# A change to a kernel

A Trainium2 kernel in raw Bass. Each change is traced through the code before it is run; then its result is given, and at the end why.

## The inputs

From the reference program:

~~~python
kernel_name = 'mk_gps_d1_gnn_r8_5834b6'
~~~

The reference program's inputs, by name, type and shape:

~~~text
x: float32 [6250, 256]
src: int32 [106250]
dst: int32 [106250]
L0_gnn_ln_w: float32 [256]
L0_gnn_ln_b: float32 [256]
L0_gnn_W1: float32 [256, 512]
L0_gnn_att_src1: float32 [8, 64]
L0_gnn_att_dst1: float32 [8, 64]
L0_gnn_b1: float32 [512]
L0_gnn_W2: float32 [512, 256]
L0_gnn_att_src2: float32 [1, 256]
L0_gnn_att_dst2: float32 [1, 256]
L0_gnn_b2: float32 [256]
L0_mix_t: float32 [4]
L0_mix_w_qkv: float32 [256, 384]
L0_mix_mem_kv: float32 [2, 4, 32, 4]
L0_mix_w_out: float32 [128, 256]
L0_mix_b_out: float32 [256]
L0_mix_g_out: float32 [256]
L0_mix_g_pre: float32 [256]
L0_ffn_gate_w: float32 [256, 8]
L0_ffn_gate_b: float32 [8]
L0_ffn_w1: float32 [8, 256, 1024]
L0_ffn_b1: float32 [8, 1024]
L0_ffn_w2: float32 [8, 1024, 256]
L0_ffn_b2: float32 [8, 256]
~~~

## The kernel

This version passes the check below. Parts that the changes do not touch are left out, as marked.

~~~python
from contextlib import ExitStack
import math
import concourse.bass as bass
from concourse import mybir
F32 = mybir.dt.float32
I32 = mybir.dt.int32
BF16 = mybir.dt.bfloat16
ALU = mybir.AluOpType
ACT = mybir.ActivationFunctionType
X = mybir.AxisListType.X
RMAX = bass.bass_isa.ReduceOp.max
IndexOn = bass.IndirectOffsetOnAxis
P = 128
N, D = 6250, 256
# ... lines 15 to 17 left out
E = 106250
GROUP = 2 * P
GROUPS = -(-E // GROUP)
CROSS = TILES - 1
STEPS = GROUPS + CROSS
# ... lines 23 to 30 stand in the diff
ROW1 = 2 * HALF
ROW2 = D + 2
# ... lines 33 to 39 left out
EXPERTS, FF = 8, 1024
# ... lines 41 to 45 left out
def tiles(eng, first, last, unroll):
    whole = (last - first) // unroll
    if whole > 1:
        with eng.Fori(0, whole) as i:
            for u in range(unroll):
                yield i * unroll + (first + u), (first + u) % unroll
    else:
        whole = 0
    for s in range(first + whole * unroll, last):
        yield s, s % unroll
def turns(eng, first, last, ring):
    whole = (last - first) // ring
    with eng.Fori(0, whole) as i:
        for u in range(ring):
            yield i * ring + (first + u), (first + u) % ring, i + (first + u) // ring
    for s in range(first + whole * ring, last):
        yield s, s % ring, s // ring
# ... lines 63 to 74 stand in the diff
    def at(self, base):
        self.base, self.n = base, 0
    def link(self, ins):
        self.n += 1
        ins.then_inc(self.sem, 1)
        self.eng.wait_ge(self.sem, self.base + self.n)
    def closed(self, per_step):
        assert self.n == per_step, self.n
def carver(arena):
    taken = [0]
    def place(name, shape):
        n = math.prod(shape[1:])
        part = arena[:, taken[0]:taken[0] + n]
# ... lines 88 to 95 left out
def gps_program(nc, x, src, dst, ln_w, ln_b, W1, att_s1, att_d1, b1, W2, att_s2, att_d2, b2,
# ... lines 97 to 99 left out
    with root:
# ... lines 101 to 111 left out
        def allocator(stack):
            def sb(name, shape, dt=F32):
                return stack.enter_context(nc.sbuf_tensor(name, shape, dt))
            def sem(name):
                taken.append(nc.alloc_semaphore(name=name))
# ... lines 117 to 119 left out
        PS = root.enter_context(nc.psum_tensor("PS", [P, 8, 512], F32))
# ... lines 121 to 125 left out
        SRC = sb("SRC", [P, SLOTS], I32)
        DST = sb("DST", [P, SLOTS])
        TK = sb("TK", [1, STEPS], I32)
# ... lines 129 to 145 left out
        weights = sb("weights", [P, 8 * FF + 2 * D + 2 * FF // P])
# ... lines 147 to 149 left out
        dev.update(c1=c1, c2=c2, w1=w1, w2=w2)
# ... lines 151 to 164 left out
def front(nc, allocator, dev):
    PS, ident, iota_row, ones, mean, rstd, unit, SRC, DST, TK, AD1 = (dev[k] for k in (
# ... lines 167 to 170 left out
    whole = TILES - 1
    with ExitStack() as st:
# ... lines 173 to 188 left out
        tile_i = sb("tile_i", [1, 2 * GROUPS], I32)
# ... lines 190 to 213 left out
        def _(sp):
# ... lines 215 to 223 left out
            sp.dma_start(xt[0:LAST, whole, :], x[whole * P:N, :]).then_inc(x_in[-1], 16)
# ... lines 225 to 229 left out
            sp.dma_start(SE[:, :, :], src.rearrange("(k p) n -> p k n", p=PG)).then_inc(edges_in, 16)
            sp.dma_start(DE[:, :, :], dst.rearrange("(k p) n -> p k n", p=PG)).then_inc(edges_in, 16)
# ... lines 232 to 237 left out
        def _(pool):
            pool.memset(xt[:, whole, :], 0.0).then_inc(blanked, 1)
# ... lines 240 to 289 left out
        def _(pe):
# ... lines 291 to 313 left out
            def across():
                pe.wait_ge(edge_copied, KT)
                for j, part in enumerate((SFV, DFV)):
                    pe.transpose(PS[:, 6, j * CROSS:(j + 1) * CROSS], part[:, :], ident[0:CROSS, 0:CROSS])
                pe.transpose(PS[0:1, 7, 0:CROSS], tile_v[:, :], ident[0:CROSS, 0:CROSS]).then_inc(edge_turned, 1)
# ... lines 319 to 327 left out
            for t in range(TILES):
# ... lines 329 to 331 left out
                if t == 5:
                    pe.wait_ge(tiles_ready, 1)
                    pe.matmul(PS[:, 6, :], ones[0:1, :], tile_f[:, 0:512], start=True, stop=True)
                    pe.matmul(PS[:, 7, 0:2 * GROUPS - 512], ones[0:1, :], tile_f[:, 512:], start=True, stop=True).then_inc(tiles_spread, 1)
# ... lines 336 to 342 left out
        def _(dve):
# ... lines 344 to 392 left out
            def ends():
# ... lines 394 to 400 stand in the diff
                                             ALU.is_le, ALU.add, accum_out=slot_f[:, :]))
# ... lines 402 to 408 left out
            def edges_to_float(k):
# ... lines 410 to 417 left out
                if k == KT - 1:
# ... lines 419 to 421 left out
                    edge_.link(dve.tensor_scalar(DFV[:, :], DFV[:, :], first_v[:, :], None, ALU.subtract))
# ... lines 423 to 437 stand in the diff
                    own_.link(dve.tensor_scalar(b1m[:, :], b1c[:, :], -1.0, None, ALU.add))
                own_.link(dve.tensor_tensor(prod[:, 0:D], W2A[:, k, 1:1 + D], att2[:, j, :], ALU.mult))
                at = j * (D + 1)
                own_.link(dve.tensor_reduce(W2A[:, k, at:at + 1], prod[:, 0:D], X, ALU.add))
# ... lines 442 to 499 left out
def rounds(t, u, ring=2):
# ... lines 501 to 503 left out
class Layer:
    def __init__(self, heads, row, wide, banks, logit_cols):
        self.heads = heads
        self.row = row
        self.wide = wide
        self.banks = banks
        self.logit_cols = logit_cols
LAYER1 = Layer(H1, ROW1, ROW1, 2, [256 + a * HALF + j for a in range(2) for j in range(4)])
LAYER2 = Layer(1, ROW2, D + 1, 1, [0])
def walk(nc, allocator, dev, layer, table, AD, ADM, SELF, ACC, arena=None):
    PS, ident, iota_row, ones, SRC, DST, TK = (dev[k] for k in (
# ... lines 515 to 517 left out
    B = 4
    NB = SLOTS // B
    RING = 6
    assert SLOTS % B == 0
    with ExitStack() as st:
# ... lines 523 to 526 left out
        S = place(tag + "S", [P, RING, B, P])
# ... lines 528 to 541 left out
        summed = sem(tag + "summed")
# ... lines 543 to 585 left out
        def tile_of(eng, k):
            return eng.value_load(TK[0:1, bass.ds(k, 1)], min_val=0, max_val=TILES - 1)
        def tiles_of(eng, n):
# ... lines 589 to 598 stand in the diff
            fetch(0, 0)
            for n in range(1, RING):
                fetch(n, n)
            pool.wait_ge(flag_ready, 1)
            with pool.If(pool.value_load(wide[0:1, 0:1], min_val=0, max_val=1) > 0):
                for s, _ in tiles(pool, 0, SLOTS, 1):
                    pool.wait_ge(xused, s + 1)
# ... lines 606 to 615 stand in the diff
                act.activation(idx[:, r, :], SRC[:, bass.ds(n * B, B)], ACT.Copy).then_inc(staged, 1)
            def copy_turned(n, r):
                act.wait_ge(turned, n + 1)
                if not isinstance(n, int) or n > 1:
# ... lines 620 to 628 left out
            def scale_last(n, r):
                if H == 8:
                    act.wait_ge(weighed, n + 1)
                    for h in range(H):
                        at, w = h // 4 * HALF + h % 4 * C1, h // 4 * HALF + 4 * C1 + h % 4
# ... lines 634 to 642 left out
            with act.If(act.value_load(wide[0:1, 0:1], min_val=0, max_val=1) > 0):
                act.activation(xidx[:, :], SRC[:, 0:1], ACT.Copy).then_inc(xstaged, 1)
                for s, _ in tiles(act, 1, SLOTS, 1):
                    act.wait_ge(xfetched, 16 * s)
                    act.activation(xidx[:, :], SRC[:, bass.ds(s, 1)], ACT.Copy).then_inc(xstaged, 1)
# ... lines 648 to 655 left out
            def step(n, r):
                scale_last(n + 1, (r + 1) % RING)
                weigh(n + 2, (r + 2) % RING)
                copy_turned(n + 3, (r + 3) % RING)
            for n, r, q in turns(act, 0, NB - RING, RING):
                act.wait_ge(fetched[r], filled(q))
                stage(n + RING, r)
                step(n, r)
            for n in range(NB - RING, NB - 3):
                step(n, n % RING)
            scale_last(NB - 2, (NB - 2) % RING)
            weigh(NB - 1, (NB - 1) % RING)
            scale_last(NB - 1, (NB - 1) % RING)
        @block.tensor
        def _(pe):
            def turn(n, r):
                pe.wait_ge(hot, n + 1)
                if not isinstance(n, int) or n > 1:
                    pe.wait_ge(st_ready, n - 1)
                out = PS[:, 4 + r % 2, :].bitcast(BF16)
                for b in range(B):
# ... lines 677 to 688 stand in the diff
                                             parts[:, i, bass.ds(at, 1), :].rearrange("p a b -> p (a b)"), start=i == 0, stop=i == 2)
                last.then_inc(spread, 1)
            def sum_up(n, r, k, j, slots):
                pe.wait_ge(scaled, 2 * n + slots[0] // 2 + 1)
                if H == 8 and B - 1 in slots:
                    pe.wait_ge(act_scaled, n + 1)
                if not isinstance(n, int) or k > 1:
                    pe.wait_ge(merged, k)
                for b in slots:
                    for a in range(layer.banks):
                        if H == 8:
                            lhsT, rhs = S[:, r, b, :], G[:, r, b, a * HALF:(a + 1) * HALF]
                        else:
# ... lines 702 to 712 stand in the diff
            pe.wait_ge(ext_ready, 1)
            pe.transpose(PS[0:2 * H, 6, 0:P], ext[:, :], ident[:, :]).then_inc(ext_turned, 1)
# ... lines 715 to 717 left out
            with pe.If(pe.value_load(wide[0:1, 0:1], min_val=0, max_val=1) > 0):
                for s, _ in tiles(pe, 0, SLOTS, 1):
# ... lines 720 to 724 left out
                    last.then_inc(spread_out, 1)
            pe.wait_ge(ident_ready, 1)
# ... lines 727 to 741 stand in the diff
        @block.vector
        def _(dve):
            def one_hot(n, r, slots=range(B)):
                for b in slots:
                    last = dve.tensor_scalar(S[:, r, b, :], iota_row[:, :], DST[:, bass.ds(n * B + b, 1)], None, ALU.is_equal)
                if B - 1 in slots:
# ... lines 748 to 770 left out
            def scale(n, r, j):
                dve.wait_ge(weighed, n + 1)
                for b in (2 * j, 2 * j + 1)[:1 if H == 8 and j == 1 else 2]:
# ... lines 774 to 777 left out
                    else:
                        last = dve.tensor_scalar(SW[:, r % 2, b, :], iota_row[:, :], DST[:, bass.ds(n * B + b, 1)],
                                                 PW[:, r, b, :], ALU.is_equal, ALU.mult)
                last.then_inc(scaled, 1)
            def merge(k, j):
                t = tile_of(dve, k)
                dve.wait_ge(summed, k + 1)
                dve.wait_ge(merged, k + 1)
                if H == 8:
                    acc = ACC[:, bass.ds(t, 1), :].rearrange("p t (a c) -> p (t a) c", a=2)
                    dve.tensor_tensor(acc, acc, PS[:, 2 * j:2 * j + 2, 0:HALF], ALU.add).then_inc(merged, 1)
# ... lines 789 to 800 stand in the diff
                           (lambda b: one_hot(n + 4, (r + 4) % RING, (b,))) if hots else lambda b: None)
# ... lines 802 to 822 left out
            with dve.If(dve.value_load(wide[0:1, 0:1], min_val=0, max_val=1) > 0):
# ... lines 824 to 827 left out
                def largest(k, slots):
                    t = dve.value_load(TK[0:1, bass.ds(k, 1)], min_val=0, max_val=TILES - 1)
                    xown_.at(1 + slots[0] * per)
                    for s in slots:
                        dve.wait_ge(xfetched, 16 * s + 16)
                        xown_.link(dve.tensor_scalar(XS[:, :], iota_row[:, :], DST[:, bass.ds(s, 1)], None, ALU.is_equal))
                        xown_.link(dve.tensor_scalar(off[:, :], XS[:, :], 1.0, BIG, ALU.subtract, ALU.mult))
                        for h, c in enumerate(layer.logit_cols):
                            xown_.link(dve.tensor_scalar(diag[:, h, :], ident[:, :], XG[:, c:c + 1], None, ALU.mult))
                        dve.sem_inc(xused, 1)
                        dve.sem_inc(cols, 1)
                        dve.wait_ge(spread_out, s + 1)
                        if H == 8:
                            xown_.link(dve.tensor_reduce(mxs[:, :].rearrange("p (a b) -> p a b", a=2),
                                                         PS[:, 0:2, :].rearrange("p a (b e) -> p a b e", b=4), X, ALU.max))
                        else:
                            xown_.link(dve.tensor_reduce(mxs[:, :], PS[:, 0, 0:P], X, ALU.max))
# ... lines 845 to 854 stand in the diff
            bound_.link(dve.tensor_tensor(XZ[:, :, :], AD[:, :, 0:H], AD[:, :, H:2 * H], ALU.add))
# ... lines 856 to 864 left out
            logits(0, 0, 0)
# ... lines 866 to 909 stand in the diff
    at = first
    for stage, (start, items, every, depth) in MIX.items():
        for n in places(eng, at, start, 6):
            yield n, None, None, 0
        body = start + items * every
        for lo, hi in ((start, min(start + depth, body + depth)), (start + depth, body), (max(body, start + depth), body + depth)):
            for n in places(eng, lo, hi, 6 * every):
                m = n.base - start
                yield n, stage, At(n.loop, n.step // every, m // every), m % every
        at = body + depth
    for n in places(eng, at, last, 6):
        yield n, None, None, 0
def walk2(nc, allocator, dev, table, AD, ADM, SELF, ACC, XR, rings):
    PS, ident, iota_row, ones, SRC, DST, TK = (dev[k] for k in (
# ... lines 924 to 926 left out
    B = 4
    NB = SLOTS // B
    RING = 6
# ... lines 930 to 932 left out
    with ExitStack() as st:
# ... lines 934 to 937 left out
        S = place("w1_S", [P, HOT, B, P // 2]).bitcast(BF16)
# ... lines 939 to 946 left out
        staged, hot, turned, st_ready, spread, z_ready, weighed, scaled, summed, merged, own, ident_ready, split, parts_ready, released = (
            sem("w1_" + n) for n in ("staged", "hot", "turned", "st_ready", "spread", "z_ready", "weighed", "scaled", "summed", "merged",
# ... lines 949 to 991 left out
        b_exp, b_turned, b_ek, b_used = (sem("b_" + n) for n in ("exp", "turned", "ek", "used"))
# ... lines 993 to 1000 left out
        def tiles_of(eng, n):
            return [tile_of(eng, k) for k, _, _ in steps_of(n)]
# ... lines 1003 to 1009 left out
        def _(sp):
# ... lines 1011 to 1032 left out
                a, b = 7 * c, min(7 * c + 7, TILES - 1)
                sp.dma_start(XR[:, a:b, 0:D], x[a * P:b * P, :].rearrange("(t p) n -> p t n", p=P)).then_inc(xc_in[c], 16)
# ... lines 1035 to 1044 stand in the diff
            fetch(0, 0)
            for n in range(1, RING):
                fetch(n, n)
            pool.wait_ge(flag_ready, 1)
            with pool.If(pool.value_load(wide[0:1, 0:1], min_val=0, max_val=1) > 0):
                for s, _ in tiles(pool, 0, SLOTS, 1):
                    pool.wait_ge(xused, s + 1)
# ... lines 1052 to 1061 stand in the diff
                act.activation(idx[:, r, :], SRC[:, bass.ds(n * B, B)], ACT.Copy).then_inc(staged, 1)
            def copy_turned(n, r):
                act.wait_ge(turned, n + 1)
                if not isinstance(n, int) or n > 1:
# ... lines 1066 to 1070 left out
            def keys(a):
                def normal(t):
                    if t.among(TILES):
                        if t.fixed and t.base == 0:
                            act.wait_ge(prepared, 1)
                        act.wait_ge(xa_in[t.slot(6)], t.round(6) * 16 + 16)
# ... lines 1077 to 1079 left out
                        act.activation(YA[:, t.slot(2), :], XA[:, t.slot(6), :], ACT.Identity, bias=column(nmu, t.n), scale=column(unit, t.n)).then_inc(a_y, 1)
                def copy(t):
                    if t.among(TILES):
# ... lines 1083 to 1085 left out
                        act.activation(YTA[:, t.slot(2), :, :], PS[:, 1, 0:2 * P].rearrange("p (k q) -> p k q", k=2), ACT.Copy).then_inc(a_yt, 1)
# ... lines 1087 to 1095 left out
            def context(a):
# ... lines 1097 to 1106 left out
                def copy(g):
                    if g.among(PAIRS):
# ... lines 1109 to 1112 left out
                        act.activation(EK[0:rows, g.slot(2), 0:j, :], PS[0:rows, 1, 0:j * P].rearrange("p (j c) -> p j c", j=j), ACT.Copy).then_inc(b_ek, 1)
# ... lines 1114 to 1171 left out
            with act.If(act.value_load(wide[0:1, 0:1], min_val=0, max_val=1) > 0):
                act.activation(xidx[:, :], SRC[:, 0:1], ACT.Copy).then_inc(xstaged, 1)
                for s, _ in tiles(act, 1, SLOTS, 1):
                    act.wait_ge(xfetched, 16 * s)
                    act.activation(xidx[:, :], SRC[:, bass.ds(s, 1)], ACT.Copy).then_inc(xstaged, 1)
# ... lines 1177 to 1183 left out
            def step(n, r):
                weigh(n + 2, (r + 2) % RING)
                copy_turned(n + 3, (r + 3) % RING)
            for b, mixing, a, phase in schedule(act, 0, NB - RING):
                n, r = b.n, b.slot(RING)
                act.wait_ge(fetched[r], b.round(RING) * (16 * B) + 16 * B)
# ... lines 1190 to 1194 left out
                step(n, r)
                if mixing == "queries":
                    queries(a, phase)
            for n in range(NB - RING, NB - 3):
                step(n, n % RING)
            weigh(NB - 1, (NB - 1) % RING)
        @block.tensor
        def _(pe):
            def turn(n, r, h):
                pe.wait_ge(hot, n + 1)
                if not isinstance(n, int) or n > 1:
                    pe.wait_ge(st_ready, n - 1)
                out = PS[:, 4 + r % 2, :].bitcast(BF16)
# ... lines 1208 to 1219 stand in the diff
                                             parts[:, i, bass.ds(at, 1), :].rearrange("p a b -> p (a b)"), start=i == 0, stop=i == 2)
                last.then_inc(spread, 1)
            def sum_up(n, r, k, j, slots):
                pe.wait_ge(scaled, 2 * n + slots[0] // 2 + 1)
                if not isinstance(n, int) or k > 1:
                    pe.wait_ge(merged, k)
                for b in slots:
                    last = pe.matmul(PS[:, 2 * j, 0:W], SW[:, r % 2, b, :], G[:, r, b, 1:1 + W], start=b == slots[0], stop=b == slots[-1])
# ... lines 1228 to 1237 stand in the diff
                        pe.wait_ge(prepared, 2)
                    keys(a)
                elif mixing == "context":
                    context(a)
                for step_ in mine[len(mine) // 2:]:
                    sum_up(n, r, *step_)
            def keys(a):
                def turn_y(t):
                    if t.among(TILES):
                        pe.wait_ge(a_y, t.n + 1)
                        if not t.fixed or t.base > 0:
                            pe.wait_ge(a_yt, t.n)
                        for k in range(2):
                            last = pe.transpose(PS[:, 1, k * P:(k + 1) * P], YA[:, t.slot(2), k * P:(k + 1) * P], ident[:, :])
# ... lines 1252 to 1296 left out
            def queries(a, phase):
                def turn_q(t):
                    if t.among(TILES):
                        pe.wait_ge(c_qn, t.n + 1)
                        pe.wait_ge(c_yt, min(t.n + 3, TILES) if t.fixed else t.n + 3)
                        if not t.fixed or t.base > 0:
                            pe.wait_ge(c_qt, t.n)
                        pe.transpose(PS[:, 1, 2 * P:3 * P], q[:, t.slot(2), :], ident[:, :]).then_inc(c_qturned, 1)
# ... lines 1305 to 1314 left out
                def product_o(t):
                    if t.among(TILES):
                        pe.wait_ge(c_qt, t.n + 1)
                        pe.wait_ge(c_exp, min(t.n + 3, TILES) if t.fixed else t.n + 3)
# ... lines 1319 to 1333 left out
                if phase == 1:
                    turn_q(a.back(3))
                    turn_y(a)
                    product_o(a.back(4))
                    product_q(a.back(1))
# ... lines 1339 to 1343 left out
            with pe.If(pe.value_load(wide[0:1, 0:1], min_val=0, max_val=1) > 0):
                for s, _ in tiles(pe, 0, SLOTS, 1):
# ... lines 1346 to 1348 left out
            pe.wait_ge(ident_ready, 1)
# ... lines 1350 to 1358 stand in the diff
                if mixing == "fold":
# ... lines 1360 to 1366 stand in the diff
        @block.vector
        def _(dve):
            mix_ = Chain(dve, mix_own)
            def one_hot(n, h, slots=range(B)):
                for b in slots:
                    last = dve.tensor_scalar(S[:, h, b, :], iota_row[:, :], DST[:, bass.ds(n * B + b, 1)], None, ALU.is_equal)
                if B - 1 in slots:
# ... lines 1374 to 1390 left out
            def scale(n, r, j):
                dve.wait_ge(weighed, n + 1)
                for b in (2 * j, 2 * j + 1):
                    last = dve.tensor_scalar(SW[:, r % 2, b, :], iota_row[:, :], DST[:, bass.ds(n * B + b, 1)],
                                             PW[:, r, b, :], ALU.is_equal, ALU.mult)
                last.then_inc(scaled, 1)
            def merge(k, j):
                t = tile_of(dve, k)
                dve.wait_ge(summed, k + 1)
                dve.wait_ge(merged, k + 1)
                acc = ACC[:, bass.ds(t, 1), :].rearrange("p t c -> p (t c)")
                dve.tensor_tensor(acc, acc, PS[:, 2 * j, 0:W], ALU.add).then_inc(merged, 1)
            def step(b, hots=True, more=True):
# ... lines 1404 to 1412 stand in the diff
                           (lambda c: one_hot(n + 4, (b.slot(HOT) + 4) % HOT, (c,))) if hots else lambda c: None)
# ... lines 1414 to 1454 left out
            def queries(a, phase):
                def largest(t):
                    if t.among(TILES):
                        dve.wait_ge(c_q, t.n + 1)
                        dve.tensor_reduce(nqm[:, t.slot(2), :], PS[:, 3, 0:QK].rearrange("p (h d) -> p h d", h=MH), X, ALU.max,
                                          negate=True).then_inc(c_max, 1)
# ... lines 1461 to 1468 left out
                def inverse(t):
                    if t.base % 6 == 0 and t.among(TILES):
                        w = min(6, TILES - t.base) if t.fixed else 6
                        at = ss[:, bass.ds(t.n, w)]
                        dve.wait_ge(c_root, t.round(6) + 1)
# ... lines 1474 to 1511 left out
            with dve.If(dve.value_load(wide[0:1, 0:1], min_val=0, max_val=1) > 0):
# ... lines 1513 to 1515 left out
                def largest(k, slots):
                    t = dve.value_load(TK[0:1, bass.ds(k, 1)], min_val=0, max_val=TILES - 1)
                    xown_.at(1 + slots[0] * 5)
                    for s in slots:
                        dve.wait_ge(xfetched, 16 * s + 16)
                        xown_.link(dve.tensor_scalar(XS[:, :], iota_row[:, :], DST[:, bass.ds(s, 1)], None, ALU.is_equal))
                        xown_.link(dve.tensor_scalar(off[:, :], XS[:, :], 1.0, BIG, ALU.subtract, ALU.mult))
                        xown_.link(dve.tensor_scalar(diag[:, :], ident[:, :], XG[:, 0:1], None, ALU.mult))
                        dve.sem_inc(xused, 1)
                        dve.sem_inc(cols, 1)
                        dve.wait_ge(spread_out, s + 1)
                        xown_.link(dve.tensor_reduce(mxs[:, :], PS[:, 0, 0:P], X, ALU.max))
# ... lines 1528 to 1537 stand in the diff
            bound_.link(dve.tensor_tensor(XZ[:, :, :], AD[:, :, 0:1], AD[:, :, 1:2], ALU.add))
            bound_.link(dve.scalar_tensor_tensor(XZ[:, :, :], XZ[:, :, :], SLOPE, XZ[:, :, :], ALU.mult, ALU.max))
# ... lines 1540 to 1569 left out
def between(nc, allocator, dev, ACC, SELF, AD2):
    PS, ident, table1, table2 = (dev[k] for k in ("PS", "ident", "table1", "table2"))
# ... lines 1572 to 1575 left out
    RING = 16
    with ExitStack() as st:
# ... lines 1578 to 1586 left out
        mine_scaled, mine_added, summed, q_ready = sem("mine_scaled"), sem("mine_added"), sem("f_summed"), sem("f_q_ready")
# ... lines 1588 to 1600 left out
        def _(sp):
            def fetch(t):
                sp.dma_start(HR[:, t % 4, :], table1[t * P:(t + 1) * P, :]).then_inc(mine_in[t % 4], 16)
# ... lines 1604 to 1631 left out
        def _(dve):
# ... lines 1633 to 1638 left out
            def sum_here(t):
                dve.wait_ge(mine_scaled, t + 1)
                o4 = by_head(HP[:, t % RING, :])
                dve.tensor_tensor(o4, o4, others(t), ALU.add).then_inc(summed, 1)
            def quotient(t):
                if on_vector(t):
                    dve.wait_ge(summed, t // 4 + 1)
# ... lines 1646 to 1685 left out
        def _(act):
# ... lines 1687 to 1704 left out
            for g in range(GR):
                mine = members(g)
# ... lines 1707 to 1715 left out
        def _(pe):
# ... lines 1717 to 1735 left out
            for g in range(GR):
                mine = members(g)
# ... lines 1738 to 1744 left out
def load_weights(sp, dev, e, u, done):
    def at(a):
        return a[bass.ds(e, 1)]
    sp.dma_start(dev["w1"][:, u, :, :], at(dev["ew1"]).rearrange("a (k p) f -> p (a k) f", p=P)).then_inc(done, 16)
    sp.dma_start(dev["c1"][:, u, :], at(dev["eb1"]).rearrange("a (k p) -> p (a k)", p=P)).then_inc(done, 16)
    sp.dma_start(dev["c2"][:, u, :], at(dev["eb2"]).rearrange("a n -> (a n)").partition_broadcast(P)).then_inc(done, 16)
    sp.dma_start(dev["w2"][:, u, :, :], at(dev["ew2"]).rearrange("a (k p) n -> p (a k) n", p=P)).then_inc(done, 16)
PARTS = (13, 18, 12, 6)
def deliver(nc, allocator, dev, ACC, SELF, XR, weights_in):
    PS, ident, ones, iota_row, table2, xbuf, out = (dev[k] for k in ("PS", "ident", "ones", "iota_row", "table2", "xbuf", "out"))
    AT = [sum(PARTS[:g]) for g in range(len(PARTS) + 1)]
# ... lines 1756 to 1758 left out
    with ExitStack() as st:
# ... lines 1760 to 1769 left out
        lmax, first, psum_, place, full = (sb(n, [P, TILES]) for n in ("lmax", "first", "psum_", "place", "full"))
# ... lines 1771 to 1781 left out
        summed, x1_ready, own, record = sem("r_summed"), sem("r_x1_ready"), sem("r_own"), sem("r_record")
        to_root, rooted, to_norm, loaded = sem("g_to_root"), sem("g_rooted"), sem("g_to_norm"), sem("g_loaded")
        xn_ready, turned, copied, lg_done, gate_sum = sem("xn_ready"), sem("g_turned"), sem("g_copied"), sem("lg_done"), sem("g_gate_sum")
        shifted, exped, hot, counted, put_ready, consts = (sem("t_" + n) for n in ("shifted", "exped", "hot", "counted", "put", "consts"))
# ... lines 1786 to 1788 left out
        def _(sp):
            def fetch(t, u):
                sp.dma_start(HR[:, u, :], table2[bass.ds(t * P, P), :]).then_inc(mine_in[u], 16)
# ... lines 1792 to 1795 left out
            for t, u in tiles(sp, 4, TILES, 4):
                sp.wait_ge(summed, t - 3)
# ... lines 1798 to 1820 left out
        def _(dve):
# ... lines 1822 to 1826 left out
            def total(t):
                dve.wait_ge(mine_in[t % 4], 16 * (t // 4) + 16)
                dve.scalar_tensor_tensor(ACC[:, t, 0:D], HR[:, t % 4, 1:D + 1], SELF[:, t, :], ACC[:, t, 0:D], ALU.mult, ALU.add).then_inc(summed, 1)
            def quotient(t):
                dve.wait_ge(summed, t + 1)
# ... lines 1832 to 1845 left out
            def choose(g):
# ... lines 1847 to 1872 left out
                dve.tensor_tensor(OH[:, s, :], all_(order[:, :]), each(first[:, s]), ALU.is_equal).then_inc(hot, 1)
# ... lines 1874 to 1930 left out
        def _(pe):
# ... lines 1932 to 1938 left out
            def product(t, g):
                at = (t - AT[g]) * EXPERTS
# ... lines 1941 to 1944 left out
            def count(g):
# ... lines 1946 to 1967 left out
def experts(nc, allocator, dev, weights_in):
    PS, ident, xbuf, out = (dev[k] for k in ("PS", "ident", "xbuf", "out"))
# ... lines 1970 to 1973 left out
    with ExitStack() as st:
# ... lines 1975 to 2062 left out
        def _(act):
            for e, u in tiles(act, 0, EXPERTS, 2):
                act.wait_ge(weights_in[u], (e - u) * 32 + 64)
                for c, (at, n) in enumerate(CH):
                    for f in range(KF):
                        act.wait_ge(up, 2 * KF * e + KF * c + f + 1)
                        act.activation(HT[:, f, at:at + n], PS[:, 2 + f % 2, 0:n], ACT.Relu, bias=c1[:, u, f:f + 1]).then_inc(relu, 1)
# ... lines 2070 to 2161 left out
~~~

## The check

Each version is built for the chip and then run in the instruction-level simulator with its race detector on. The run must end, and the outputs must be finite and agree with the reference within bounds. A version can fail by a data race, a semaphore race, a deadlock, NaN or inf, wrong values, a read of memory that it has not written, or a refusal by the build. The simulator fills memory that was never written with NaN and refuses most reads of bytes that still belong to an earlier tile.

## Change 1, to the kernel above

~~~diff
--- before.py
+++ after.py
@@ -23,8 +23,10 @@
 SLOTS = 2 * GROUPS + CROSS
 KT = 4
 PG = GROUPS // KT
-PAIRED = GROUPS // 2
-assert PG * KT == GROUPS and PG <= P and GROUPS % 2 == 0 and CROSS % 4 == 0
+VPB = CROSS // KT
+PAIRED, ALONE = PG // 2, VPB // 4
+BLOCK = PAIRED + ALONE
+assert PG * KT == GROUPS and PG <= P and PG % 2 == 0 and VPB * KT == CROSS and VPB % 4 == 0
 H1, C1 = 8, 64
 F1 = H1 * C1
 HALF = 4 * C1 + 4
@@ -63,12 +65,45 @@
 def ring4(eng):
     yield from ((t, t) for t in range(4))
     yield from tiles(eng, 4, TILES, 4)
-def steps_of(n):
-    if isinstance(n, int) and n >= PAIRED:
-        return [(GROUPS + 4 * (n - PAIRED) + b, b % 2, (b,)) for b in range(4)]
-    return [(2 * n + j, j, (2 * j, 2 * j + 1)) for j in range(2)]
-def sums_after(n):
-    return steps_of(n)[-1][0] + 1
+class At:
+    def __init__(self, loop, step, base):
+        self.loop, self.step, self.base = loop, step, base
+    @property
+    def fixed(self):
+        return self.loop is None
+    @property
+    def n(self):
+        return self.base if self.fixed else self.loop * self.step + self.base
+    def back(self, k):
+        return At(self.loop, self.step, self.base - k)
+    def slot(self, ring):
+        assert self.fixed or self.step % ring == 0
+        return self.base % ring
+    def round(self, ring):
+        assert self.fixed or self.step % ring == 0
+        return self.base // ring if self.fixed else self.loop * (self.step // ring) + self.base // ring
+    def among(self, count):
+        return not self.fixed or 0 <= self.base < count
+def places(eng, first, last, unroll):
+    cuts = sorted({first, last} | {c for k in range(KT) for c in (BLOCK * k + PAIRED - 3, BLOCK * (k + 1) + 1) if first < c < last})
+    for lo, hi in zip(cuts, cuts[1:]):
+        whole = (hi - lo) // unroll
+        if whole > 1 and 1 <= lo % BLOCK and hi - 1 - lo // BLOCK * BLOCK < PAIRED - 3:
+            with eng.Fori(0, whole) as i:
+                for u in range(unroll):
+                    yield At(i, unroll, lo + u)
+            lo += whole * unroll
+        for n in range(lo, hi):
+            yield At(None, unroll, n)
+def steps_of(b):
+    b = At(None, 1, b) if isinstance(b, int) else b
+    k, i = divmod(b.base, BLOCK)
+    if i >= PAIRED:
+        assert b.fixed
+        return [((PG + VPB) * k + PG + 4 * (i - PAIRED) + v, v % 2, (v,)) for v in range(4)]
+    return [(2 * b.n + (PG + VPB - 2 * BLOCK) * k + j, j, (2 * j, 2 * j + 1)) for j in range(2)]
+def sums_after(b):
+    return steps_of(b)[-1][0] + 1
 class Chain:
     def __init__(self, eng, sem):
         self.eng, self.sem, self.base, self.n = eng, sem, 0, 0
@@ -394,7 +429,7 @@
                 dve.wait_ge(ends_in, 16)
                 edge_.link(dve.tensor_scalar(tile_i[:, :], last_i[:, :], 7, None, ALU.arith_shift_right))
                 dve.tensor_copy(tile_f[:, :], tile_i[:, :]).then_inc(tiles_ready, 1)
-                dve.tensor_copy(TK[:, 0:GROUPS], tile_i[:, :].rearrange("a (g h) -> a g h", h=2)[:, :, 0])
+                dve.tensor_copy(TK[:, :].rearrange("a (k s) -> a k s", k=KT)[:, :, 0:PG], tile_i[:, :].rearrange("a (k g h) -> a k g h", k=KT, h=2)[:, :, :, 0])
             def crossings():
                 dve.wait_ge(tiles_spread, 1)
                 edge_.link(dve.tensor_scalar(junk[:, :], PS[0:CROSS, 6:8, :].rearrange("p a b -> p (a b)")[:, 0:2 * GROUPS], lane[:, :], None,
@@ -423,15 +458,17 @@
                     dve.engine_nop().then_inc(edges_float, 1)
             def edge_rows(k):
                 dve.wait_ge(edge_turned, k + 1)
-                part = slice(2 * k * PG, 2 * (k + 1) * PG)
+                part = slice(4 * BLOCK * k, 4 * BLOCK * k + 2 * PG)
                 ps = PS[:, 6 + k % 2, 0:4 * PG].rearrange("p (a h k) -> p a h k", a=2, h=2)
                 dve.tensor_copy(SRC[:, part].rearrange("p (k h) -> p h k", h=2), ps[:, 0, :, :])
                 dve.tensor_copy(DST[:, part].rearrange("p (k h) -> p h k", h=2), ps[:, 1, :, :]).then_inc(edge_copied, 1)
             def across_rows():
                 dve.wait_ge(edge_turned, KT + 1)
-                dve.tensor_copy(SRC[:, 2 * GROUPS:], PS[:, 6, 0:CROSS])
-                dve.tensor_copy(DST[:, 2 * GROUPS:], PS[:, 6, CROSS:2 * CROSS])
-                dve.tensor_copy(TK[:, GROUPS:], PS[0:1, 7, 0:CROSS])
+                def by_block(a):
+                    return a.rearrange("p (k v) -> p k v", k=KT)
+                dve.tensor_copy(by_block(SRC[:, :])[:, :, 2 * PG:], by_block(PS[:, 6, 0:CROSS]))
+                dve.tensor_copy(by_block(DST[:, :])[:, :, 2 * PG:], by_block(PS[:, 6, CROSS:2 * CROSS]))
+                dve.tensor_copy(by_block(TK[:, :])[:, :, PG:], by_block(PS[0:1, 7, 0:CROSS]))
             def second(k, j):
                 if k == 0 and j == 0:
                     dve.wait_ge(w2_in, 4 * 16)
@@ -589,10 +626,10 @@
             return [tile_of(eng, k) for k, _, _ in steps_of(n)]
         @block.gpsimd
         def _(pool):
-            def fetch(n, r):
+            def fetch(n, r, before=None):
                 pool.wait_ge(staged, n + 1)
-                if not isinstance(n, int) or n >= RING:
-                    pool.wait_ge(summed, sums_after(n - RING))
+                if before is not None:
+                    pool.wait_ge(summed, sums_after(before))
                 pool.sem_inc(released, 1)
                 for b in range(B):
                     pool.indirect_dma_start(G[:, r, b, :], None, table, IndexOn(ap=idx[:, r, b:b + 1], axis=0)).then_inc(fetched[r], 16)
@@ -606,10 +643,8 @@
                     pool.wait_ge(xstaged, s + 1)
                     pool.sem_inc(xreleased, 1)
                     pool.indirect_dma_start(XG[:, :], None, table, IndexOn(ap=xidx[:, 0:1], axis=0)).then_inc(xfetched, 16)
-            for n, r in tiles(pool, RING, PAIRED, RING):
-                fetch(n, r)
-            for n in range(PAIRED, NB):
-                fetch(n, n % RING)
+            for b in places(pool, 0, NB - RING, RING):
+                fetch(b.n + RING, b.slot(RING), b)
         @block.scalar
         def _(act):
             def stage(n, r):
@@ -677,12 +712,13 @@
                     upper = S[:, r, b, :].bitcast(BF16).rearrange("p (q two) -> p q two", two=2)[:, :, 1]
                     last = pe.transpose(out[:, b * P:(b + 1) * P], upper, ident16[:, :])
                 last.then_inc(turned, 1)
-            def spread_nodes(n, r, t=None):
-                t = tiles_of(pe, n) if t is None else t
+            def spread_nodes(b_, t=None):
+                n, r = b_.n, b_.slot(RING)
+                t = tiles_of(pe, b_) if t is None else t
                 pe.wait_ge(st_ready, n + 1)
                 if not isinstance(n, int) or n > 1:
                     pe.wait_ge(z_ready, n - 1)
-                for (_, j, slots), at in zip(steps_of(n), t):
+                for (_, j, slots), at in zip(steps_of(b_), t):
                     for b in slots:
                         for i in range(3):
                             last = pe.matmul(PS[:, 6 + r % 2, b * 2 * H:(b + 1) * 2 * H], ST[:, r % 2, b, :],
@@ -702,11 +738,12 @@
                             lhsT, rhs = SW[:, r % 2, b, :], G[:, r, b, 1:1 + W]
                         last = pe.matmul(PS[:, 2 * j + a, 0:W // layer.banks], lhsT, rhs, start=b == slots[0], stop=b == slots[-1])
                 last.then_inc(summed, 1)
-            def step(n, r):
-                t, mine = tiles_of(pe, n + 2), steps_of(n)
+            def step(b):
+                n, r = b.n, b.slot(RING)
+                t, mine = tiles_of(pe, b.back(-2)), steps_of(b)
                 for step_ in mine[:len(mine) // 2]:
                     sum_up(n, r, *step_)
-                spread_nodes(n + 2, (r + 2) % RING, t)
+                spread_nodes(b.back(-2), t)
                 for step_ in mine[len(mine) // 2:]:
                     sum_up(n, r, *step_)
                 turn(n + 3, (r + 3) % RING)
@@ -727,15 +764,12 @@
             turn(0, 0)
             turn(1, 1)
             pe.wait_ge(parts_ready, 1)
-            spread_nodes(0, 0)
+            spread_nodes(At(None, RING, 0))
             turn(2, 2)
-            spread_nodes(1, 1)
-            step(0, 0)
-            for n, r in tiles(pe, 1, PAIRED - 2, RING):
-                step(n, r)
-            for n in range(PAIRED - 2, NB - 3):
-                step(n, n % RING)
-            spread_nodes(NB - 1, (NB - 1) % RING)
+            spread_nodes(At(None, RING, 1))
+            for b in places(pe, 0, NB - 3, RING):
+                step(b)
+            spread_nodes(At(None, RING, NB - 1))
             for n in range(NB - 3, NB):
                 for step_ in steps_of(n):
                     sum_up(n, n % RING, *step_)
@@ -789,12 +823,13 @@
                 else:
                     acc = ACC[:, bass.ds(t, 1), :].rearrange("p t c -> p (t c)")
                     dve.tensor_tensor(acc, acc, PS[:, 2 * j, 0:W], ALU.add).then_inc(merged, 1)
-            def step(n, r, q, hots=True, more=True):
+            def step(b, hots=True, more=True):
+                n, r, q = b.n, b.slot(RING), b.round(RING)
                 scale(n + 1, (r + 1) % RING, 0)
                 if not isinstance(n, int) or n > 0:
-                    merge(*steps_of(n - 1)[-1][:2])
+                    merge(*steps_of(b.back(1))[-1][:2])
                 scale(n + 1, (r + 1) % RING, 1)
-                for k, j, _ in steps_of(n)[:-1]:
+                for k, j, _ in steps_of(b)[:-1]:
                     merge(k, j)
                 if more:
                     logits(n + 2, (r + 2) % RING, q + (r + 2) // RING,
@@ -845,10 +880,11 @@
                         m = MX[:, bass.ds(t, 1), :].rearrange("p a b -> p (a b)")
                         xown_.link(dve.tensor_tensor(m, m, mxs[:, :], ALU.max))
                     xown_.closed(len(slots) * per)
-                for k, _ in tiles(dve, 0, GROUPS, 1):
-                    largest(k, (2 * k, 2 * k + 1))
-                for v, _ in tiles(dve, 0, CROSS, 1):
-                    largest(v + GROUPS, (v + 2 * GROUPS,))
+                for c in range(KT):
+                    for k, _ in tiles(dve, 0, PG, 1):
+                        largest(k + (PG + VPB) * c, (2 * k + 4 * BLOCK * c, 2 * k + 4 * BLOCK * c + 1))
+                    for v, _ in tiles(dve, 0, VPB, 1):
+                        largest(v + (PG + VPB) * c + PG, (v + 4 * BLOCK * c + 2 * PG,))
             bound_.link(dve.tensor_copy(ADM[:, :, 0:H], AD[:, :, H:2 * H]))
             bound_.link(dve.tensor_tensor(XZ[:, :, :], MX[:, :, :], AD[:, :, H:2 * H], ALU.add))
             bound_.link(dve.scalar_tensor_tensor(ADM[:, :, H:2 * H], XZ[:, :, :], SLOPE, XZ[:, :, :], ALU.mult, ALU.max))
@@ -866,44 +902,13 @@
             logits(1, 1, 0)
             scale(0, 0, 0)
             scale(0, 0, 1)
-            step(0, 0, 0)
-            for n, r, q in turns(dve, 1, PAIRED, RING):
-                step(n, r, q)
-            for n in range(PAIRED, NB - 4):
-                step(n, n % RING, n // RING)
+            for b in places(dve, 0, NB - 4, RING):
+                step(b)
             for n in (NB - 4, NB - 3):
-                step(n, n % RING, n // RING, hots=False)
-            step(NB - 2, (NB - 2) % RING, 0, more=False)
+                step(At(None, RING, n), hots=False)
+            step(At(None, RING, NB - 2), more=False)
             for k, j, _ in steps_of(NB - 2)[-1:] + steps_of(NB - 1):
                 merge(k, j)
-class At:
-    def __init__(self, loop, step, base):
-        self.loop, self.step, self.base = loop, step, base
-    @property
-    def fixed(self):
-        return self.loop is None
-    @property
-    def n(self):
-        return self.base if self.fixed else self.loop * self.step + self.base
-    def back(self, k):
-        return At(self.loop, self.step, self.base - k)
-    def slot(self, ring):
-        assert self.fixed or self.step % ring == 0
-        return self.base % ring
-    def round(self, ring):
-        assert self.fixed or self.step % ring == 0
-        return self.base // ring if self.fixed else self.loop * (self.step // ring) + self.base // ring
-    def among(self, count):
-        return not self.fixed or 0 <= self.base < count
-def places(eng, first, last, unroll):
-    whole = (last - first) // unroll
-    if whole > 1:
-        with eng.Fori(0, whole) as i:
-            for u in range(unroll):
-                yield At(i, unroll, first + u)
-        first += whole * unroll
-    for n in range(first, last):
-        yield At(None, unroll, n)
 MIX = {"prepare": (2, 0, 1, 3), "keys": (5, TILES, 1, 5), "context": (59, 2 * (TILES // 4), 1, 5), "fold": (88, 0, 1, 5),
        "queries": (94, TILES, 2, 22)}
 def schedule(eng, first, last):
@@ -1035,10 +1040,10 @@
             sp.dma_start(XR[0:LAST, TILES - 1, 0:D], x[(TILES - 1) * P:N, :]).then_inc(xc_in[6], 16)
         @block.gpsimd
         def _(pool):
-            def fetch(n, r):
+            def fetch(n, r, before=None):
                 pool.wait_ge(staged, n + 1)
-                if not isinstance(n, int) or n >= RING:
-                    pool.wait_ge(summed, sums_after(n - RING))
+                if before is not None:
+                    pool.wait_ge(summed, sums_after(before))
                 pool.sem_inc(released, 1)
                 for b in range(B):
                     pool.indirect_dma_start(G[:, r, b, :], None, table, IndexOn(ap=idx[:, r, b:b + 1], axis=0)).then_inc(fetched[r], 16)
@@ -1052,10 +1057,8 @@
                     pool.wait_ge(xstaged, s + 1)
                     pool.sem_inc(xreleased, 1)
                     pool.indirect_dma_start(XG[:, :], None, table, IndexOn(ap=xidx[:, 0:1], axis=0)).then_inc(xfetched, 16)
-            for n, r in tiles(pool, RING, PAIRED, RING):
-                fetch(n, r)
-            for n in range(PAIRED, NB):
-                fetch(n, n % RING)
+            for b in places(pool, 0, NB - RING, RING):
+                fetch(b.n + RING, b.slot(RING), b)
         @block.scalar
         def _(act):
             def stage(n, r):
@@ -1208,12 +1211,13 @@
                 for b in range(B):
                     last = pe.transpose(out[:, b * P:(b + 1) * P], S[:, h, b, :], ident16[:, :])
                 last.then_inc(turned, 1)
-            def spread_nodes(n, r, t=None):
-                t = tiles_of(pe, n) if t is None else t
+            def spread_nodes(b_, t=None):
+                n, r = b_.n, b_.slot(RING)
+                t = tiles_of(pe, b_) if t is None else t
                 pe.wait_ge(st_ready, n + 1)
                 if not isinstance(n, int) or n > 1:
                     pe.wait_ge(z_ready, n - 1)
-                for (_, j, slots), at in zip(steps_of(n), t):
+                for (_, j, slots), at in zip(steps_of(b_), t):
                     for b in slots:
                         for i in range(3):
                             last = pe.matmul(PS[:, 6 + r % 2, b * 2:(b + 1) * 2], ST[:, r % 2, b, :],
@@ -1228,10 +1232,10 @@
                 last.then_inc(summed, 1)
             def step(b, mixing=None, a=None):
                 n, r, h = b.n, b.slot(RING), b.slot(HOT)
-                t, mine = tiles_of(pe, n + 2), steps_of(n)
+                t, mine = tiles_of(pe, b.back(-2)), steps_of(b)
                 for step_ in mine[:len(mine) // 2]:
                     sum_up(n, r, *step_)
-                spread_nodes(n + 2, (r + 2) % RING, t)
+                spread_nodes(b.back(-2), t)
                 turn(n + 3, (r + 3) % RING, (h + 3) % HOT)
                 if mixing == "keys":
                     if a.fixed and a.base == 3:
@@ -1350,9 +1354,9 @@
             turn(0, 0, 0)
             turn(1, 1, 1)
             pe.wait_ge(parts_ready, 1)
-            spread_nodes(0, 0)
+            spread_nodes(At(None, RING, 0))
             turn(2, 2, 2)
-            spread_nodes(1, 1)
+            spread_nodes(At(None, RING, 1))
             step(At(None, RING, 0))
             for b, mixing, a, phase in schedule(pe, 1, NB - 3):
                 step(b, mixing, a)
@@ -1360,7 +1364,7 @@
                     fold(a.base)
                 elif mixing == "queries":
                     queries(a, phase)
-            spread_nodes(NB - 1, (NB - 1) % RING)
+            spread_nodes(At(None, RING, NB - 1))
             for n in range(NB - 3, NB):
                 for step_ in steps_of(n):
                     sum_up(n, n % RING, *step_)
@@ -1404,9 +1408,9 @@
                 n, r = b.n, b.slot(RING)
                 scale(n + 1, (r + 1) % RING, 0)
                 if not b.fixed or n > 0:
-                    merge(*steps_of(n - 1)[-1][:2])
+                    merge(*steps_of(b.back(1))[-1][:2])
                 scale(n + 1, (r + 1) % RING, 1)
-                for k, j, _ in steps_of(n)[:-1]:
+                for k, j, _ in steps_of(b)[:-1]:
                     merge(k, j)
                 if more:
                     logits(n + 2, (r + 2) % RING, b.back(-2).round(RING),
@@ -1528,10 +1532,11 @@
                         m = MX[:, bass.ds(t, 1), :].rearrange("p a b -> p (a b)")
                         xown_.link(dve.tensor_tensor(m, m, mxs[:, :], ALU.max))
                     xown_.closed(len(slots) * 5)
-                for k, _ in tiles(dve, 0, GROUPS, 1):
-                    largest(k, (2 * k, 2 * k + 1))
-                for v, _ in tiles(dve, 0, CROSS, 1):
-                    largest(v + GROUPS, (v + 2 * GROUPS,))
+                for c in range(KT):
+                    for k, _ in tiles(dve, 0, PG, 1):
+                        largest(k + (PG + VPB) * c, (2 * k + 4 * BLOCK * c, 2 * k + 4 * BLOCK * c + 1))
+                    for v, _ in tiles(dve, 0, VPB, 1):
+                        largest(v + (PG + VPB) * c + PG, (v + 4 * BLOCK * c + 2 * PG,))
             bound_.link(dve.tensor_copy(ADM[:, :, 0:1], AD[:, :, 1:2]))
             bound_.link(dve.tensor_tensor(XZ[:, :, :], MX[:, :, :], AD[:, :, 1:2], ALU.add))
             bound_.link(dve.scalar_tensor_tensor(ADM[:, :, 1:2], XZ[:, :, :], SLOPE, XZ[:, :, :], ALU.mult, ALU.max))
~~~

### Trace

1. Hunks in order.
   - Constants: VPB, PAIRED, ALONE, BLOCK.
   - `At` and `places` move up; `places`, `steps_of` and `sums_after` are rewritten.
   - `TK` first fill, `edge_rows`, `across_rows`: new placement inside SRC, DST, TK.
   - walk pool: `fetch(..., before)` driven by `places`; G slots, `summed`.
   - walk PE: `spread_nodes`, `step`, drivers; PS banks 0-3, 6, 7.
   - walk DVE: `step`, `largest`, drivers; ACC, MX.
   - The old `At`/`places` are removed, while `schedule` stays as it was.
   - walk2 pool, PE and DVE: the same edits, with PE driven by `schedule`.

2. Constants. N = 6250 gives TILES = 49 and CROSS = 48. GROUPS = ceil(106250/256) = 416, STEPS = 464, SLOTS = 880. PG = 104, VPB = 12, PAIRED = 52, ALONE = 3, BLOCK = 55. NB = 880/4 = 220 = 4*55. The asserts hold: 104*4 = 416, 12*4 = 48, 12 % 4 = 0.

3. Are all slots written? `edge_rows(k)` fills 220k to 220k+207. `by_block(SRC[:, :])[:, :, 2 * PG:]` is 4 by 220 cut to 4 by 12, matching `PS[:, 6, 0:CROSS]` as 4 by 12. TK is 4 by 116: columns 0..103 come from `tile_i` viewed (4, 104, 2) at h = 0, and 104..115 from bank 7. Every element of SRC, DST and TK has one writer, and the shapes agree. The reads are PSUM or SBUF on the Vector engine, which may access both. Closed.

4. `steps_of` by hand. n = 0 gives steps 0, 1. n = 51 gives 102, 103. n = 52 has i = 52 and gives 104..107. n = 54 gives 112..115. n = 55 has k = 1, so 2*55 + 6 = 116, 117. n = 219 gives 348 + 104 + 8 + v = 460..463. Steps are contiguous and end at STEPS - 1, and j alternates. Closed.

5. Does a looped `At` ever cross a block? For `places(dve, 0, 216, 6)` the cuts are 0, 49, 56, 104, 111, 159, 166, 214, 216. The first piece has `lo % BLOCK` = 0, so it is unrolled. The piece 56..104 has lo % 55 = 1 and 103 - 55 = 48 < 49, so it loops 8 times with bases 56..61. `b.back(1)` reaches 55 and `b.back(-2)` reaches at most 105 at run time, which is i = 50 < 52. Both stay in block 1. `slot(6)` and `round(6)` have step 6. Closed by the cuts.

6. walk pool: `fetch(b.n + RING, b.slot(RING), b)` for b = 0..213 covers 6..219, and waits `sums_after(b)`. For b = 0 that is `summed` >= 2; for b = 52 it is 108, after step 107. The G slot is free by then. Closed.

7. walk PE: `places(pe, 0, 217, 6)` runs steps 0..216, spreading 2..218 and turning 3..219. The prologue spreads 0 and 1, and the tail spreads 219 and sums 217..219. DVE: `places` 0..215, then 216, 217, then 218, then the final merges. Each index occurs once. `largest` uses slots 220c + 2k and 220c + 208 + v, in rising order for `xown_.at(1 + slots[0] * per)`. Closed.

8. walk2 calls `places` through the untouched `schedule`. Do all its arguments suit the new body? The three pairs are `(start, min(start + depth, body + depth)), (start + depth, body), (max(body, start + depth), body + depth)`. For `"prepare": (2, 0, 1, 3)`, body = 2 and the pairs are (2, 5), (5, 2), (5, 5). The middle pair is reversed.

9. The removed body with (5, 2): whole = -3 // 6 = -1, no loop, and `range(5, 2)` is empty. The new body: `cuts = sorted({first, last} | {...})` with 5 < c < 2 adding nothing, so cuts = [2, 5]. The `zip` then gives lo = 2, hi = 5, whole = 0, and `for n in range(lo, hi)` yields 2, 3, 4. The pair (5, 5) gives one cut and yields nothing. Thus the schedule runs 0/1, 2, 3, 4, 2, 3, 4, 5, and so on.

10. The same for `"fold": (88, 0, 1, 5)`: body = 88, and the middle pair (93, 88) sorts to [88, 93], so 88..92 are yielded twice. "keys" has (10, 54), "context" (64, 83) and "queries" (116, 192). Those are ascending, and cuts at 49, 159 and 166 split them correctly, with 166 - 94 = 72 keeping the phase even.

11. Who uses it? `schedule(pe, 1, NB - 3)` and `schedule(act, 0, NB - RING)` are printed; the Vector driver line is left out. The pool driver is `places(pool, 0, NB - RING, RING)`, which does not repeat. So PE runs `step(2)`, `step(3)`, `step(4)` twice.

12. Does a wait stop the repeated PE `step(2)`? Its `sum_up(2, 2, 4, 0, (0, 1))` waits `scaled` >= 5 and `merged` >= 4. Both were met before the first step 2 ended, and these semaphores only count up in the printed lines. So there is no block here, and therefore no hang at this point.

13. PSUM. The repeated k = 4 matmul writes `PS[:, 2 * j, 0:W]` with j = 0, bank 0. Just before, the first step 4 wrote k = 8 to bank 0 and k = 9 to bank 2. The Vector engine's merge of k = 8 waits `dve.wait_ge(summed, k + 1)`, 9, and reads bank 0. `merge` waits `merged` >= k + 1 and adds one, so `merged` is k + 2 after merge k. PE's last guard, for k = 9, is `merged` >= 9, which proves merge 7 only. Nothing orders merge 8's read of bank 0 before the repeated write. The Trainium skill's PSUM page says that two engines on one bank and quadrant are not arbitrated, and that semaphores must keep them apart.

14. SBUF. The repeated `sum_up(2, ...)` reads `G[:, 2, 0:2, 1:1+W]`. Pool's `fetch(8, 2, b=2)` is released at `summed` >= 6, which the first step 2 reaches, plus `staged` >= 9. Its indirect DMA then refills slot 2 while PE is free to read it again. PE has no wait for that DMA before the second read. This is a second unordered pair.

15. Other outcomes. `summed` is 6 ahead afterwards, so later pool waits are too weak and more overwrites follow. Repeated sums also add wrong partials, but values are compared only at the end. The repeated "prepare" and "fold" bodies are partly left out; whether one holds a Python assertion that trips cannot be read here.

16. Weighing. The new layout, block arithmetic and first walk hold up. The fault is `sorted` turning an empty descending range into an ascending one, which repeats steps 2..4 early in walk2. Its waits are already satisfied, so PE runs on unguarded. The forecast is a data race on bank 0 of PS or on G slot 2, ahead of any wrong value; a later hang or a build assertion is less likely.

Verdict before the run: it fails with a data race (chance of passing: 4 in 100).

### Result

The version failed with a data race.

~~~text
RaceCondition: Single-core race (core 0)
READ(weights) without proper synchronization with prior op WRITE(weights) that updates w1_fetched2 to 80, but this READ only waited on w1_fetched2 >= 64 since its last clear or decrement (16 increments before that are not counted). The prior op is SDMA packets on SWDGE queue 0 (qPoolDynamic) engines 0,1,2,3,4,5,6,7,8,9,10,11,12,13,14,15 (#914 on engine 0).
Prior Instruction I-22445 :  PL DMACopy out=[dt.float32@weights_set+2064:[[8720, 128], [1, 258]]] in=[dt.float32@table2_set:[[258, 6272], [1, 258]], dt.int32@w1_idx_set+8:[[24, 128], [1, 1]], R[Pool_last_index_22443]] queue=qPoolDynamic mode=Copy oob_is_err=True cce_op=AluOpType.bypass single_packet=False ant_dge_precooked=False  update:S[w1_fetched2]+=16
Current Instruction I-27433 :  PE Matmult wait:S[w1_merged]>=4 out=[dt.float32@PS_set:[[4096, 128], [1, 257]]] in=[dt.float32@weights_set+2065:[[8720, 128], [1, 257]], dt.float32@weights_set+6192:[[8720, 128], [1, 128]]] start_tensor_calc=True stop_tensor_calc=False tile_size=(128, 128) tile_position=(0, 0) 
~~~

## Trying a fix

Steps 9 and 14 found this. The message's read is the repeated `sum_up` for k = 4 (`w1_merged` >= 4) on G slot 2, offset 2064 = 2*4*258; `w1_fetched2` 80 belongs to the refill for n = 8, while 64 covers only n = 2.

~~~diff
--- before.py
+++ after.py
@@ -86,4 +86,5 @@
         return not self.fixed or 0 <= self.base < count
 def places(eng, first, last, unroll):
+    last = max(first, last)
     cuts = sorted({first, last} | {c for k in range(KT) for c in (BLOCK * k + PAIRED - 3, BLOCK * (k + 1) + 1) if first < c < last})
     for lo, hi in zip(cuts, cuts[1:]):
~~~

With `last` held at `first` or above, the pairs (5, 2) and (93, 88) give one cut and yield nothing, so steps 2..4 and 88..92 occur once on every scheduled engine. Ascending ranges, the new layout and the block cuts are untouched. The remaining risk is a mixing stage that now passes from a loop to fixed steps at 152..165 and back to a loop at 166, where left-out lines may treat fixed steps specially. That risk looks small. Chance of passing: 86 in 100.

The patched version passed the check.

The run confirms that with `last = max(first, last)` the reversed pairs yield nothing, and that neither the mixed looped and fixed steps nor the left-out stage lines, which the forecast could only guess at, break the check; the patched version was not run on a chip. The patch cures the fault by removing the repeated steps, adds no wait and gives up nothing of the change. No other printed place sorts its range ends.

## Why change 1 failed

The deciding rule is in the code and the message: a read of a refilled G slot must be ordered after that refill, here by the refill's semaphore at its full count, waited for directly or through another engine's semaphore, and the waits of the repeated `step(2)` were all met before the refill was released. Before the change the removed body protected these lines, since a reversed pair gave an empty `range`.

A chip would be harmed: the Trainium skill's DMA page lets only the full completion count show that data landed. The repeated sums also raise `summed` out of step, so wrong partials would likely reach ACC.

The trace in hindsight. The forecast of the failing run was right. Steps 8, 9 and 14 decided it, and they hold.

The result settles that the repeated step gets past its waits and that no assertion or hang comes first. Step 13's bank 0 overlap with merge 8 was not reported; the patched version does not have it, since PE no longer repeats the step. The repeated "fold" of step 10 is likewise gone there. Steps 11 and 15 rested partly on left-out lines: the Vector driver and the "prepare" and "fold" bodies.

To carry over. When a generator's range handling is rewritten, as here with `sorted`, run every caller's literal arguments through it, above all ranges that are empty because last is below first.
